# A change to a kernel

A Trainium2 kernel in Tile for eight cores. Each change is traced through the code before it is run; then its result is given, and at the end why.

## The inputs

From the reference program:

~~~python
kernel_name = 'mk_seq_preln_d1_jaxref_r8_fae5c9'
_drawn_inputs = setup_float32
def setup_float32(seed: int=0):
    np.random.seed(seed)
    _w = jnp.asarray
    def _L0_attn_setup():
        import math
        import jax, jax.numpy as jnp
        import numpy as np
        B, T, D = (2, 256, 256)
        H = 16
        HD = D // H
        key = jax.random.key(0)
        k1, k2, k3 = jax.random.split(key, 3)
        x = jax.random.normal(k1, (B, T, D), dtype=jnp.float32)
        w_attn = jax.random.normal(k2, (D, 3 * D), dtype=jnp.float32) * (1.0 / math.sqrt(D))
        w_proj = jax.random.normal(k3, (D, D), dtype=jnp.float32) * (1.0 / math.sqrt(D))
        return {'x': x, 'w_attn': w_attn, 'w_proj': w_proj}
    _L0_attn_in = _L0_attn_setup()
    def _L0_ffn_setup():
        import jax, jax.numpy as jnp
        import numpy as np
        from jax import lax
        H = 256
        I = 128
        E = 32
        K = 4
        SH_I = 256
        EPS = 1e-06
        def _rmsnorm(x, w, eps=EPS):
            var = jnp.mean(jnp.square(x.astype(jnp.float32)), axis=-1, keepdims=True)
            return (x * lax.rsqrt(var + eps)).astype(x.dtype) * w
        key = jax.random.key(0)
        ks = jax.random.split(key, 8)
        s = lambda d: 1.0 / np.sqrt(d)
        return {'x': jax.random.normal(ks[0], (2, 256, H), jnp.float32), 'norm_w': jnp.ones((H,), jnp.float32), 'router_w': jax.random.normal(ks[1], (E, H), jnp.float32) * s(H), 'w1': jax.random.normal(ks[2], (E, H, 2 * I), jnp.float32) * s(H), 'w2': jax.random.normal(ks[3], (E, I, H), jnp.float32) * s(I), 'sg': jax.random.normal(ks[4], (H, SH_I), jnp.float32) * s(H), 'su': jax.random.normal(ks[5], (H, SH_I), jnp.float32) * s(H), 'sd': jax.random.normal(ks[6], (SH_I, H), jnp.float32) * s(SH_I)}
    _L0_ffn_in = _L0_ffn_setup()
    _d = {'L0_attn_x': _L0_attn_in['x'], 'L0_attn_w_attn': _L0_attn_in['w_attn'], 'L0_attn_w_proj': _L0_attn_in['w_proj'], 'L0_ffn_norm_w': _L0_ffn_in['norm_w'], 'L0_ffn_router_w': _L0_ffn_in['router_w'], 'L0_ffn_w1': _L0_ffn_in['w1'], 'L0_ffn_w2': _L0_ffn_in['w2'], 'L0_ffn_sg': _L0_ffn_in['sg'], 'L0_ffn_su': _L0_ffn_in['su'], 'L0_ffn_sd': _L0_ffn_in['sd']}
    _x0 = _d['L0_attn_x']
    _d['L0_attn_x'] = jax.random.normal(jax.random.fold_in(jax.random.key(0), 1), (1, 1024, 256), dtype=_x0.dtype)
    del _x0
    return _d
def setup_float32(seed=0):
    import zlib
    import numpy as np
    out = dict(_drawn_inputs(seed))
    spreads = {'L0_ffn_norm_w': (1.0, 0.2)}
    factors = {}
    for name, (base, spread) in spreads.items():
        noise = np.random.default_rng([zlib.crc32(name.encode()), seed]).standard_normal(out[name].shape)
        drawn = base * np.exp(spread * noise) if base else spread * noise
        out[name] = jnp.asarray(drawn.astype(out[name].dtype))
    for name, factor in factors.items():
        out[name] = (out[name] * factor).astype(out[name].dtype)
    return out
def setup_inputs():
    return {k: jnp.asarray(v).astype(jnp.bfloat16) for k, v in setup_float32(0).items()}
~~~

## The kernel

This version passes the check below.

~~~python
from concourse import mybir
import concourse.bass as bass
ACT = mybir.ActivationFunctionType
ALU = mybir.AluOpType
BF = mybir.dt.bfloat16
F32 = mybir.dt.float32
G8 = [list(range(8))]
E = 32
def input_shard_spec():
    return {"L0_attn_x": (None, ("core_a", "core_b", "hbm"), None)}
def kernel(tc, ins, outs):
    nc = tc.nc
    x, wat, wpr = ins["L0_attn_x"], ins["L0_attn_w_attn"], ins["L0_attn_w_proj"]
    out = outs[0]
    PE, DVE, POOL, SP = mybir.EngineType.PE, mybir.EngineType.DVE, mybir.EngineType.Pool, mybir.EngineType.SP
    ACTE = mybir.EngineType.Activation
    from contextlib import ExitStack
    with ExitStack() as es:
        cst = es.enter_context(tc.sbuf_pool(name="cst", bufs=1))
        wk = es.enter_context(tc.sbuf_pool(name="wk", bufs=1))
        rot = es.enter_context(tc.sbuf_pool(name="rot", bufs=3))
        pbig = es.enter_context(tc.psum_pool(name="pbig", bufs=2))
        pms = es.enter_context(tc.psum_pool(name="pms", bufs=1))
        pacc = es.enter_context(tc.psum_pool(name="pacc", bufs=1))
        es.enter_context(tc.manual_schedule(engines={PE, DVE, POOL, ACTE, SP}))
        xs = cst.tile([128, 256], BF, name="xs")
        nc.sync.dma_start(out=xs[:], in_=x[0])
        watt = cst.tile([128, 2, 768], BF, name="watt")
        nc.scalar.dma_start(out=watt[:], in_=wat[:, :].rearrange("(k p) c -> p k c", p=128))
        rws = cst.tile([E, 256], BF, name="rws")
        nc.sync.dma_start(out=rws[:], in_=ins["L0_ffn_router_w"][:, :])
        nw = cst.tile([128, 2], BF, name="nw")
        nc.sync.dma_start(out=nw[:], in_=ins["L0_ffn_norm_w"][:].rearrange("(k p) -> p k", p=128))
        wpro = cst.tile([128, 2, 256], BF, name="wpro")
        nc.sync.dma_start(out=wpro[:], in_=wpr[:, :].rearrange("(k p) c -> p k c", p=128))
        wd = []
        def wload(o, i, after=None):
            d = nc.sync.dma_start(out=o, in_=i)
            if after is None and len(wd) >= 11:
                after = wd[-4]
            if after is not None:
                tc.add_manual_dep(d.ins, after.ins.name, mybir.DependencyInfo(
                    mybir.DependencyClass.Sync, mybir.DependencyReason.DATA), reason="pace")
            wd.append(d)
        w1 = cst.tile([128, E + 2, 2, 256], BF, name="w1")
        w2 = cst.tile([128, E + 2, 256], BF, name="w2")
        sg = ins["L0_ffn_sg"][:, :].rearrange("(k p) (s c) -> p s k c", p=128, s=2)
        su = ins["L0_ffn_su"][:, :].rearrange("(k p) (s c) -> p s k c", p=128, s=2)
        for s in range(2):
            wload(w1[:, s, :, 0:128], sg[:, s])
            wload(w1[:, s, :, 128:256], su[:, s])
        w1v = ins["L0_ffn_w1"][:, :, :].rearrange("e (k p) c -> p e k c", p=128)
        w2v = ins["L0_ffn_w2"][:, :, :].rearrange("e p c -> p e c")
        wload(w1[:, 2:4], w1v[:, 0:2])
        wload(w2[:, 0:2, :], ins["L0_ffn_sd"][:, :].rearrange("(s p) c -> p s c", p=128))
        wload(w1[:, 4:6], w1v[:, 2:4])
        wsrc = cst.tile([128, 512], BF, name="wsrc")
        nc.vector.memset(wsrc[:], 0.0)
        wps = pacc.tile([128, 512], F32, name="wps", tag="macc")
        def warm_pe(n):
            for _ in range(n):
                nc.tensor.matmul(wps[:], wsrc[:, 0:128], wsrc[:], start=True, stop=True)
        warm_pe(8)
        ident = cst.tile([128, 128], BF, name="ident")
        nc.gpsimd.memset(ident[:], 0.0)
        nc.gpsimd.affine_select(out=ident[:], in_=ident[:], pattern=[[-1, 128]], compare_op=ALU.not_equal,
                                fill=1.0, base=0, channel_multiplier=1)
        mhalf = cst.tile([128, 1], F32, name="mhalf")
        nc.gpsimd.memset(mhalf[:], -0.5)
        cmask = cst.tile([128, 128], BF, name="cmask")
        nc.gpsimd.memset(cmask[:], 3e38)
        nc.gpsimd.affine_select(out=cmask[:], in_=cmask[:], pattern=[[1, 128]], compare_op=ALU.is_ge,
                                fill=0.0, base=0, channel_multiplier=-1)
        vaug = wk.tile([128, 8, 2, 17], BF, name="vaug")
        nc.vector.memset(vaug[:], 1.0)
        qka = wk.tile([64, 2, 8, 128], BF, name="qka")
        nc.vector.memset(qka[0:33, 1].bitcast(F32), 1.0019378662109375)
        nc.vector.memset(qka[0:33, 0], 0.0)
        warm = cst.tile([1, 1], F32, name="warm")
        nc.scalar.activation(warm[:], mhalf[0:1, :], ACT.Exp)
        def tile_on(sl, shape, dt, name):
            return wk.tile([128] + shape, dt, name=name)[sl]
        def ln_stats(src, sl, nm, mul=1.0, eps=1e-5):
            st = tile_on(sl, [6], F32, f"st{nm}")
            nc.vector.bn_stats(st, src)
            mv = tile_on(sl, [2], F32, f"mv{nm}")
            nc.vector.bn_aggr(mv, st)
            ve = tile_on(sl, [1], F32, f"ve{nm}")
            nc.vector.tensor_scalar(ve, mv[:, 1:2], mul, eps, ALU.mult, ALU.add)
            r = tile_on(sl, [1], F32, f"r{nm}")
            nc.gpsimd.tensor_tensor(r, ve, mhalf[sl, :], ALU.pow)
            return mv, r
        mv0, r0 = ln_stats(xs[:], slice(0, 128), "0")
        chunks = [(0, 4), (4, 8)]
        xrx = wk.tile([128, 256], BF, name="xrx")
        yr = [wk.tile([128, 2, 8, 16], BF, name=f"yr{ci}") for ci in range(2)]
        oc = [wk.tile([128, qb - qa, 256], BF, name=f"oc{ci}") for ci, (qa, qb) in enumerate(chunks)]
        cc = es.enter_context(tc.collective(
            replica_groups=G8, shared_outs=[qka[:], vaug[:], xrx[:]] + [t[:] for t in yr] + [t[:] for t in oc], sems=7))
        sqk, sv, sx, sy0, sy1, so0, so1 = cc.sems
        sy, so = (sy0, sy1), (so0, so1)
        inc = cc.remote_dma_broadcast_einops(xrx[:], xs[:], remote_sem=sx, rearrange="R (S i) d -> S (R i) d",
                                             sizes=dict(S=8))
        cc.wait_inc(sx, inc, acquire=[xrx[:]])
        xn = wk.tile([128, 256], BF, name="xn")
        nc.vector.tensor_scalar(xn[:], xs[:], mv0[:, 0:1], r0[:, 0:1], ALU.subtract, ALU.mult)
        xnT = wk.tile([128, 2, 128], BF, name="xnT")
        tp = pms.tile([128, 2, 128], BF, name="tp", tag="ms")
        for k in range(2):
            nc.tensor.transpose(tp[:, k, :], xn[:, k * 128:(k + 1) * 128], ident[:])
        nc.vector.tensor_copy(xnT[:], tp[:])
        qkp = [pbig.tile([128, 2, 128], F32, name=f"qkp{g}", tag="big") for g in range(2)]
        vp = pms.tile([128, 256], F32, name="vp", tag="gb")
        for g in range(2):
            for s in range(2):
                c0 = s * 256 + g * 128
                for k in range(2):
                    nc.tensor.matmul(qkp[g][:, s, :], watt[:, k, c0:c0 + 128], xnT[:, k, :], start=k == 0, stop=k == 1)
        for k in range(2):
            nc.tensor.matmul(vp[:], xnT[:, k, :], watt[:, k, 512:768], start=k == 0, stop=k == 1)
        qk = [wk.tile([128, 2, 128], BF, name=f"qk{g}") for g in range(2)]
        nc.vector.tensor_copy(qk[0][:], qkp[0][:])
        nc.scalar.copy(qk[1][:], qkp[1][:])
        vs = wk.tile([128, 256], BF, name="vs")
        evac = nc.vector.tensor_copy(vs[:], vp[:])
        wload(w2[:, 2:4], w2v[:, 0:2], after=evac)
        wload(w2[:, 4:6], w2v[:, 2:4])
        for b in range(4, E, 2):
            wload(w1[:, 2 + b:4 + b], w1v[:, b:b + 2])
            if b % 4 == 2:
                wload(w2[:, b:b + 4], w2v[:, b - 2:b + 2])
        inc = 0
        for g in range(2):
            inc += cc.remote_dma_broadcast_einops(qka[32 * g + 1:32 * g + 17], qk[g][:], remote_sem=sqk,
                                                  rearrange="R (S p) a t -> S p a R t")
        cc.wait_inc(sqk, inc, acquire=[qka[:]])
        inc = cc.remote_dma_broadcast_einops(vaug[:, :, :, 0:16], vs[:].rearrange("t (g s d) -> t g s d", g=2, s=8),
                                             remote_sem=sv, rearrange="R t g S d -> S t R g d")
        cc.wait_inc(sv, inc, acquire=[vaug[:]])
        rwT = cst.tile([128, 2, E], BF, name="rwT")
        tpr = pms.tile([128, 2, E], BF, name="tpr", tag="ms")
        for k in range(2):
            nc.tensor.transpose(tpr[:, k, :], rws[:, k * 128:(k + 1) * 128], ident[0:E, 0:E])
        nc.vector.tensor_copy(rwT[:], tpr[:])
        yps = {}
        def scores(ci, kb):
            qa, qb = chunks[ci]
            q0 = max(qa, kb)
            N = (qb - q0) * 128
            sp = pbig.tile([128, 2, 512], F32, name="sp", tag="big")
            for h in range(2):
                r = slice(32 * h, 32 * h + 17)
                nc.tensor.matmul(sp[:, h, 0:N], qka[r, 1, kb, :], qka[r, 0, q0:qb, :], start=True, stop=True)
            pt = rot.tile([128, 2, 512], BF, name="pt", tag="pt", bufs=4)
            nc.scalar.activation(pt[:, :, 0:N], sp[:, :, 0:N], ACT.Exp, scale=0.25)
            return pt
        def mask(ci, kb, pt):
            if kb >= chunks[ci][0]:
                nc.vector.tensor_tensor(pt[:, :, 0:128], pt[:, :, 0:128],
                                        cmask[:].unsqueeze(1).broadcast_to([128, 2, 128]), ALU.min)
        def values(ci, kb, pt):
            qa, qb = chunks[ci]
            q0 = max(qa, kb)
            if kb == 0:
                yps[ci] = pacc.tile([128, qb - qa, 2, 17], F32, name=f"yps{ci}", tag="yacc")
            for qt in range(q0, qb):
                for h in range(2):
                    nc.tensor.matmul(yps[ci][:, qt - qa, h, :], pt[:, h, (qt - q0) * 128:(qt - q0 + 1) * 128],
                                     vaug[:, kb, h, :], start=kb == 0 and qt == qa and h == 0, stop=kb == qt,
                                     skip_group_check=True)
        def yout(ci):
            qa, qb = chunks[ci]
            nq = qb - qa
            rec = wk.tile([128, nq, 2, 1], F32, name=f"rec{ci}")
            nc.vector.reciprocal(rec[:], yps[ci][:, :, :, 16:17])
            y = wk.tile([128, nq, 2, 16], BF, name=f"y{ci}")
            nc.vector.tensor_tensor(y[:], yps[ci][:, :, :, 0:16], rec[:].broadcast_to([128, nq, 2, 16]), ALU.mult)
            inc = 0
            for g in range(2):
                inc += cc.remote_dma_broadcast_einops(yr[ci][16 * qa:16 * qb, g], y[:, :, g, :], remote_sem=sy[ci],
                                                      rearrange="R (S i) q d -> S (q i) R d", sizes=dict(S=8))
            cc.wait_inc(sy[ci], inc, acquire=[yr[ci][:]])
        units = [(ci, kb) for ci, (qa, qb) in enumerate(chunks) for kb in range(qb)]
        st = [dict(), dict()]
        def pre(ci):
            c = st[ci]
            qa, qb = chunks[ci]
            T = (qb - qa) * 16
            sl = slice(16 * qa, 16 * qb)
            idt = ident[sl, sl]
            yT = wk.tile([128, 2, T], BF, name=f"yT{ci}")
            tp = pms.tile([128, 2, T], BF, name="tpy", tag="ms")
            for g in range(2):
                nc.tensor.transpose(tp[:, g, :], yr[ci][sl, g], idt)
            yield "T1"
            nc.vector.tensor_copy(yT[:], tp[:])
            yield "T1c"
            pp = pms.tile([128, 256], F32, name="pp", tag="ms")[sl]
            for g in range(2):
                nc.tensor.matmul(pp, yT[:, g, :], wpro[:, g, :], start=g == 0, stop=g == 1)
            x1 = tile_on(sl, [256], F32, f"x1{ci}")
            yield "T2"
            nc.vector.tensor_tensor(x1, pp, xrx[sl], ALU.add)
            s6 = tile_on(sl, [6], F32, f"s6{ci}")
            nc.vector.bn_stats(s6, x1)
            yield "x1"
            mv = tile_on(sl, [2], F32, f"mvc{ci}")
            nc.vector.bn_aggr(mv, s6)
            ve2 = tile_on(sl, [2], F32, f"ve2{ci}")
            r2 = tile_on(sl, [2], F32, f"r2{ci}")
            nc.vector.tensor_scalar(ve2[:, 0:1], mv[:, 1:2], 1.0 + 1e-6, 1e-11, ALU.mult, ALU.add)
            nc.gpsimd.tensor_tensor(r2[:, 0:1], ve2[:, 0:1], mhalf[sl, :], ALU.pow)
            nc.vector.tensor_scalar(ve2[:, 1:2], mv[:, 1:2], 1e-5, None, ALU.add)
            nc.gpsimd.tensor_tensor(r2[:, 1:2], ve2[:, 1:2], mhalf[sl, :], ALU.pow)
            yield "stats"
            h0 = tile_on(sl, [256], BF, f"h0{ci}")
            nc.vector.tensor_scalar(h0, x1, mv[:, 0:1], r2[:, 0:1], ALU.subtract, ALU.mult)
            yield "h0"
            tph = pms.tile([128, 2, T], BF, name="tph", tag="ms")
            for k in range(2):
                nc.tensor.transpose(tph[:, k, :], h0[:, k * 128:(k + 1) * 128], idt)
            yield "T3"
            hT = c["hT"] = wk.tile([128, 2, T], BF, name=f"hT{ci}")
            nc.vector.tensor_tensor(hT[:], tph[:], nw[:].unsqueeze(2).broadcast_to([128, 2, T]), ALU.mult)
            yield "hT"
            lp = pms.tile([128, E], F32, name="lp", tag="ms")[sl]
            for k in range(2):
                nc.tensor.matmul(lp, hT[:, k, :], rwT[:, k, :], start=k == 0, stop=k == 1)
            yield "router"
            top = tile_on(sl, [8], F32, f"top{ci}")
            nc.vector.max(top, lp)
            nm = tile_on(sl, [1], F32, f"nm{ci}")
            nc.vector.tensor_scalar(nm, top[:, 0:1], -1.0, None, ALU.mult)
            ex = tile_on(sl, [E], F32, f"ex{ci}")
            nc.scalar.activation(ex, lp, ACT.Exp, bias=nm[:, 0:1])
            yield "ex"
            gs = tile_on(sl, [1], F32, f"gs{ci}")
            gm = tile_on(sl, [E], F32, f"gm{ci}")
            nc.vector.scalar_tensor_tensor(gm, lp, top[:, 3:4], ex, ALU.is_ge, ALU.mult, accum_out=gs)
            gr = tile_on(sl, [1], F32, f"gr{ci}")
            nc.vector.reciprocal(gr, gs)
            gt = tile_on(sl, [E], BF, f"gt{ci}")
            nc.vector.tensor_scalar(gt, gm, gr[:, 0:1], 0.5, ALU.mult, ALU.mult)
            yield "gt"
            tg = pms.tile([E, T], BF, name="tg", tag="ms")
            nc.tensor.transpose(tg[:], gt, idt)
            yield "T5"
            gT = c["gT"] = wk.tile([E, T], BF, name=f"gT{ci}")
            nc.vector.tensor_copy(gT[:], tg[:])
            yield "gT"
            res = c["res"] = tile_on(sl, [256], F32, f"res{ci}")
            nc.gpsimd.tensor_scalar(res, x1, mv[:, 0:1], r2[:, 1:2], ALU.subtract, ALU.mult)
            nc.gpsimd.tensor_tensor(res, res, x1, ALU.add)
            yield "res"
        GE = 8
        groups = [(0, 2)] + [(e, min(GE, E + 2 - e)) for e in range(2, E + 2, GE)]
        bufs = {}
        def moe_up(g):
            ci, gi = seq[g]
            e, n = groups[gi]
            gu = pbig.tile([128, 2, GE, 64], F32, name="gu", tag="big")
            bufs[g] = dict(gu=gu)
            for s in range(2):
                for j in range(n):
                    for k in range(2):
                        nc.tensor.matmul(gu[:, s, j, :], w1[:, e + j, k, s * 128:(s + 1) * 128], st[ci]["hT"][:, k, :],
                                         start=k == 0, stop=k == 1)
        def moe_tanh(g):
            n, b = groups[seq[g][1]][1], bufs[g]
            b["th"] = rot.tile([128, GE, 64], BF, name="th", tag="th")
            nc.scalar.activation(b["th"][:, 0:n], b["gu"][:, 0, 0:n], ACT.Tanh, scale=0.5)
            b["u"] = rot.tile([128, GE, 64], BF, name="u", tag="u")
            nc.scalar.copy(b["u"][:, 0:n], b["gu"][:, 1, 0:n])
        def moe_silu(g):
            n, b = groups[seq[g][1]][1], bufs[g]
            b["a"] = rot.tile([128, GE, 64], BF, name="a", tag="a")
            nc.vector.scalar_tensor_tensor(b["a"][:, 0:n], b["th"][:, 0:n], 1.0, b["gu"][:, 0, 0:n], ALU.add, ALU.mult)
        def moe_gates(g):
            ci, gi = seq[g]
            e, n = groups[gi]
            b = bufs[g]
            gb = b["gb"] = pms.tile([128, GE, 64], F32, name="gb", tag="gb")
            for j in range(n):
                nc.tensor.matmul(gb[:, j, :], ident[0:E, e - 2 + j:e - 1 + j].broadcast_to([E, 128]), st[ci]["gT"][:],
                                 start=True, stop=True)
        def moe_gcopy(g):
            n, b = groups[seq[g][1]][1], bufs[g]
            b["gbs"] = rot.tile([128, GE, 64], BF, name="gbs", tag="gbs")
            nc.scalar.copy(b["gbs"][:, 0:n], b["gb"][:, 0:n])
        def moe_mul(g):
            gi = seq[g][1]
            n, b = groups[gi][1], bufs[g]
            a, u = b["a"][:, 0:n], b["u"][:, 0:n]
            if gi == 0:
                nc.vector.scalar_tensor_tensor(a, a, 0.5, u, ALU.mult, ALU.mult)
            else:
                nc.vector.tensor_tensor(a, a, u, ALU.mult)
                nc.vector.tensor_tensor(a, a, b["gbs"][:, 0:n], ALU.mult)
        def moe_down(g):
            ci, gi = seq[g]
            a = bufs[g]["a"]
            c = st[ci]
            e, n = groups[gi]
            if gi == 0:
                c["yacc"] = pacc.tile([128, 2, 64], F32, name=f"yacc{ci}", tag="macc")
            for j in range(n):
                for d in range(2):
                    nc.tensor.matmul(c["yacc"][:, d, :], w2[:, e + j, d * 128:(d + 1) * 128], a[:, j, :],
                                     start=e + j == 0 and d == 0, stop=e + j == E + 1, skip_group_check=True)
        def fin(ci):
            c = st[ci]
            qa, qb = chunks[ci]
            nq = qb - qa
            T = nq * 16
            sl = slice(16 * qa, 16 * qb)
            yT2 = wk.tile([128, 2, T], BF, name=f"yT2{ci}")
            nc.vector.tensor_copy(yT2[:], c["yacc"][:])
            tpo = pms.tile([128, 256], BF, name="tpo", tag="ms")[sl]
            for d in range(2):
                nc.tensor.transpose(tpo[:, d * 128:(d + 1) * 128], yT2[:, d, :], ident[:])
            o = tile_on(sl, [256], BF, f"o{ci}")
            nc.vector.tensor_tensor(o, tpo, c["res"], ALU.add)
            inc = cc.remote_dma_broadcast_einops(oc[ci][:], o, remote_sem=so[ci],
                                                 repeat="R (q i) d -> S (R i) q d", sizes=dict(q=nq))
            cc.wait_inc(so[ci], inc, acquire=[oc[ci][:]])
            nc.sync.dma_start(out=out[0, qa * 128:qb * 128, :].rearrange("(q p) d -> p q d", p=128), in_=oc[ci][:])
        ng = len(groups)
        seq = [(ci, gi) for ci in range(2) for gi in range(ng)]
        moe_ops = dict(u=moe_up, t=moe_tanh, s=moe_silu, g=moe_gates, c=moe_gcopy, m=moe_mul, d=moe_down)
        pts = {}
        preA = pre(0)
        preB = pre(1)
        def run(words):
            for w in words.split():
                if w[0] in "SMV" and w[1] in "AB" and w[2:].isdigit():
                    u = ("AB".index(w[1]), int(w[2:]))
                    if w[0] == "S":
                        pts[u] = scores(*u)
                    elif w[0] == "M":
                        mask(*u, pts[u])
                    else:
                        values(*u, pts.pop(u))
                elif w == "yA":
                    yout(0)
                elif w == "yB":
                    yout(1)
                elif w[:2] in ("a:", "b:"):
                    got = next(preA if w[0] == "a" else preB)
                    assert got == w[2:], (got, w)
                elif w[:2] == "fi":
                    fin("AB".index(w[3]))
                elif w[:1] in moe_ops and w[1:].isdigit():
                    moe_ops[w[:1]](int(w[1:]))
                else:
                    assert w[:4] == "warm", w
                    warm_pe(int(w[4:]))
        run("""SA0 SA1 MA0 MA1 SA2 VA0 MA2 SA3 VA1 MA3 SB0 VA2 VA3 yA SB1 SB2 VB0 SB3 VB1 a:T1 a:T1c SB4 a:T2 VB2 a:x1
               SB5 VB3 a:stats MB4 SB6 VB4 MB5 SB7 VB5 MB6 VB6 a:h0 a:T3 MB7 a:hT VB7 a:router u0 yB a:ex t0 u1 t1
               s0 a:gt m0 a:T5 a:gT g1 c1 s1 a:res m1 u2 t2 s2 b:T1 b:T1c d0 g2 c2 m2 b:T2 b:x1
               u3 t3 d1 s3 b:stats g3 c3 m3 b:h0 u4 t4 d2 b:T3 b:hT s4 g4 c4 b:router b:ex m4 b:gt
               d3 u5 t5 s5 m5 b:T5 b:gT u6 t6 s6 d4 finA g6 c6 m6 b:res
               u7 t7 s7 d5 g7 c7 m7 u8 t8 s8 d6 g8 c8 m8 u9 t9 s9 d7 g9 c9 m9 d8 d9
               finB""")
~~~

## The check

Each version is built for the chip and then run in the instruction-level simulator with its race detector on. The run must end, and the outputs must be finite and agree with the reference within bounds. A version can fail by a data race, a semaphore race, a deadlock, NaN or inf, wrong values, a read of memory that it has not written, or a refusal by the build. The simulator fills memory that was never written with NaN and refuses most reads of bytes that still belong to an earlier tile. Tile gives a tile its slot at its first write; tiles of one tag take their slots in the order in which the code first writes them, while other ready work may be reordered; a deadlock over slots is found when the kernel is built. The race detector takes semaphore waits and drains, with what follows from them, as order. Queue order serves between TensorE's matmuls and transposes, except in the row-tile case below; on another engine it does not order a compute instruction's write after an earlier compute instruction's read, whatever the distance. It also counts as data races, when nothing orders them, two engines on one PSUM bank and 32-partition quadrant, reads included; two matmuls from different row tiles of one tiling mode into one bank and quadrant; and two Pool instructions in which different Q7 cores both read or both write the same 16 partitions, the cores being counted from each operand's start partition. A wait on an engine's compute instruction covers its earlier compute instructions. Most reads of SBUF or PSUM bytes last written under another tensor's name are refused, padding included.

## Change 1, to the kernel above

~~~diff
--- before.py
+++ after.py
@@ -71,6 +71,12 @@
         nc.gpsimd.memset(cmask[:], 3e38)
         nc.gpsimd.affine_select(out=cmask[:], in_=cmask[:], pattern=[[1, 128]], compare_op=ALU.is_ge,
                                 fill=0.0, base=0, channel_multiplier=-1)
+        hsel = cst.tile([128, 8], BF, name="hsel")
+        nc.gpsimd.memset(hsel[:], 1.0)
+        nc.gpsimd.affine_select(out=hsel[:], in_=hsel[:], pattern=[[-16, 8]], compare_op=ALU.is_ge,
+                                fill=0.0, base=0, channel_multiplier=1)
+        nc.gpsimd.affine_select(out=hsel[:], in_=hsel[:], pattern=[[16, 8]], compare_op=ALU.is_ge,
+                                fill=0.0, base=15, channel_multiplier=-1)
         vaug = wk.tile([128, 8, 2, 17], BF, name="vaug")
         nc.vector.memset(vaug[:], 1.0)
         qka = wk.tile([64, 2, 8, 128], BF, name="qka")
@@ -93,11 +99,12 @@
         mv0, r0 = ln_stats(xs[:], slice(0, 128), "0")
         chunks = [(0, 4), (4, 8)]
         xrx = wk.tile([128, 256], BF, name="xrx")
+        nrx = wk.tile([128, 8], BF, name="nrx")
         yr = [wk.tile([128, 2, 8, 16], BF, name=f"yr{ci}") for ci in range(2)]
         oc = [wk.tile([128, qb - qa, 256], BF, name=f"oc{ci}") for ci, (qa, qb) in enumerate(chunks)]
         cc = es.enter_context(tc.collective(
-            replica_groups=G8, shared_outs=[qka[:], vaug[:], xrx[:]] + [t[:] for t in yr] + [t[:] for t in oc], sems=7))
-        sqk, sv, sx, sy0, sy1, so0, so1 = cc.sems
+            replica_groups=G8, shared_outs=[qka[:], vaug[:], xrx[:], nrx[:]] + [t[:] for t in yr] + [t[:] for t in oc], sems=8))
+        sqk, sv, sx, sy0, sy1, so0, so1, sf = cc.sems
         sy, so = (sy0, sy1), (so0, so1)
         inc = cc.remote_dma_broadcast_einops(xrx[:], xs[:], remote_sem=sx, rearrange="R (S i) d -> S (R i) d",
                                              sizes=dict(S=8))
@@ -137,49 +144,129 @@
         inc = cc.remote_dma_broadcast_einops(vaug[:, :, :, 0:16], vs[:].rearrange("t (g s d) -> t g s d", g=2, s=8),
                                              remote_sem=sv, rearrange="R t g S d -> S t R g d")
         cc.wait_inc(sv, inc, acquire=[vaug[:]])
+        nps = pms.tile([128, 2, 2, 8], F32, name="nps", tag="ms")
+        sq = wk.tile([128, 2, 2, 128], BF, name="sq")
+        for g in range(2):
+            nc.vector.tensor_tensor(sq[:, g], qk[g][:], qk[g][:], ALU.mult)
+            for a in range(2):
+                nc.tensor.matmul(nps[:, g, a, :], sq[:, g, a, :], hsel[:], start=True, stop=True)
+        nmax = wk.tile([128, 1], BF, name="nmax")
+        nc.vector.tensor_reduce(nmax[:], nps[:], mybir.AxisListType.XYZ, ALU.max)
+        inc = cc.remote_dma_broadcast_einops(nrx[:].rearrange("p (r f) -> p r f", f=1), nmax[:], remote_sem=sf,
+                                             repeat="R p f -> S p R f")
+        cc.wait_inc(sf, inc, acquire=[nrx[:]])
         rwT = cst.tile([128, 2, E], BF, name="rwT")
         tpr = pms.tile([128, 2, E], BF, name="tpr", tag="ms")
         for k in range(2):
             nc.tensor.transpose(tpr[:, k, :], rws[:, k * 128:(k + 1) * 128], ident[0:E, 0:E])
         nc.vector.tensor_copy(rwT[:], tpr[:])
         yps = {}
+        sps, allpt, ran, exped, masked, summed = {}, {}, [], set(), set(), set()
         def scores(ci, kb):
+            u = (ci, kb)
             qa, qb = chunks[ci]
             q0 = max(qa, kb)
             N = (qb - q0) * 128
-            sp = pbig.tile([128, 2, 512], F32, name="sp", tag="big")
+            sp = sps[u] = pbig.tile([128, 2, 512], F32, name="sp", tag="big")
             for h in range(2):
                 r = slice(32 * h, 32 * h + 17)
                 nc.tensor.matmul(sp[:, h, 0:N], qka[r, 1, kb, :], qka[r, 0, q0:qb, :], start=True, stop=True)
-            pt = rot.tile([128, 2, 512], BF, name="pt", tag="pt", bufs=4)
-            nc.scalar.activation(pt[:, :, 0:N], sp[:, :, 0:N], ACT.Exp, scale=0.25)
-            return pt
-        def mask(ci, kb, pt):
+            ran.append(u)
+        def exps(ci, kb):
+            u = (ci, kb)
+            qa, qb = chunks[ci]
+            N = (qb - max(qa, kb)) * 128
+            if u not in allpt:
+                allpt[u] = rot.tile([128, 2, 512], BF, name="pt", tag="pt", bufs=8)
+            nc.scalar.activation(allpt[u][:, :, 0:N], sps[u][:, :, 0:N], ACT.Exp, scale=0.25)
+            exped.add(u)
+        def mask(ci, kb):
+            u = (ci, kb)
             if kb >= chunks[ci][0]:
-                nc.vector.tensor_tensor(pt[:, :, 0:128], pt[:, :, 0:128],
+                nc.vector.tensor_tensor(allpt[u][:, :, 0:128], allpt[u][:, :, 0:128],
                                         cmask[:].unsqueeze(1).broadcast_to([128, 2, 128]), ALU.min)
-        def values(ci, kb, pt):
+            masked.add(u)
+        def values(ci, kb):
+            u = (ci, kb)
             qa, qb = chunks[ci]
             q0 = max(qa, kb)
-            if kb == 0:
+            if ci not in yps:
                 yps[ci] = pacc.tile([128, qb - qa, 2, 17], F32, name=f"yps{ci}", tag="yacc")
             for qt in range(q0, qb):
                 for h in range(2):
-                    nc.tensor.matmul(yps[ci][:, qt - qa, h, :], pt[:, h, (qt - q0) * 128:(qt - q0 + 1) * 128],
+                    nc.tensor.matmul(yps[ci][:, qt - qa, h, :], allpt[u][:, h, (qt - q0) * 128:(qt - q0 + 1) * 128],
                                      vaug[:, kb, h, :], start=kb == 0 and qt == qa and h == 0, stop=kb == qt,
                                      skip_group_check=True)
+            summed.add(u)
+        ys = {}
         def yout(ci):
             qa, qb = chunks[ci]
             nq = qb - qa
             rec = wk.tile([128, nq, 2, 1], F32, name=f"rec{ci}")
             nc.vector.reciprocal(rec[:], yps[ci][:, :, :, 16:17])
-            y = wk.tile([128, nq, 2, 16], BF, name=f"y{ci}")
+            y = ys[ci] = wk.tile([128, nq, 2, 16], BF, name=f"y{ci}")
             nc.vector.tensor_tensor(y[:], yps[ci][:, :, :, 0:16], rec[:].broadcast_to([128, nq, 2, 16]), ALU.mult)
+        def ysend(ci):
+            qa, qb = chunks[ci]
+            y = ys[ci]
             inc = 0
             for g in range(2):
                 inc += cc.remote_dma_broadcast_einops(yr[ci][16 * qa:16 * qb, g], y[:, :, g, :], remote_sem=sy[ci],
                                                       rearrange="R (S i) q d -> S (q i) R d", sizes=dict(S=8))
             cc.wait_inc(sy[ci], inc, acquire=[yr[ci][:]])
+        def guard(step):
+            if step == 3:
+                red = gd["red"] = wk.tile([128, 1], BF, name="red")
+                nc.vector.tensor_reduce(red[:], nrx[:], mybir.AxisListType.X, ALU.max)
+            elif step == 4:
+                rps = gd["rps"] = pms.tile([1, 128], F32, name="rps", tag="ms")
+                nc.tensor.matmul(rps[:], gd["red"][:], ident[:], start=True, stop=True)
+            elif step == 5:
+                m1 = wk.tile([1, 1], F32, name="m1")
+                nc.vector.tensor_reduce(m1[:], gd["rps"][:], mybir.AxisListType.X, ALU.max)
+                fl = gd["fl"] = wk.tile([1, 1], mybir.dt.int32, name="fl")
+                nc.vector.tensor_scalar(fl[:], m1[:], 280.0, None, ALU.is_gt)
+            elif step == 6:
+                gd["rv"] = nc.values_load(gd["fl"][:], engines=[PE, DVE, POOL, ACTE])
+            else:
+                with tc.If(gd["rv"] > 0):
+                    shift()
+                    for u in list(ran):
+                        scores(*u)
+                        exps(*u)
+                        if u in masked:
+                            mask(*u)
+                        if u in summed:
+                            values(*u)
+        def shift():
+            qmask = wk.tile([128, 128], F32, name="qmask")
+            nc.gpsimd.memset(qmask[:], 3e38)
+            nc.gpsimd.affine_select(out=qmask[:], in_=qmask[:], pattern=[[-1, 128]], compare_op=ALU.is_ge,
+                                    fill=-1e30, base=0, channel_multiplier=1)
+            mx = wk.tile([128, 16], F32, name="mx")
+            for h in range(2):
+                r = slice(32 * h, 32 * h + 17)
+                for qt in range(8):
+                    sp = pbig.tile([128, 2, 512], F32, name="sp", tag="big")
+                    n = qt + 1
+                    for b in range(0, n, 4):
+                        w = min(4, n - b)
+                        nc.tensor.matmul(sp[:, b // 4, 0:w * 128], qka[r, 0, qt, :], qka[r, 1, b:b + w, :],
+                                         start=True, stop=True)
+                    d = sp[:, qt // 4, (qt % 4) * 128:(qt % 4 + 1) * 128]
+                    nc.vector.tensor_tensor(d, d, qmask[:], ALU.min)
+                    nc.vector.tensor_reduce(mx[:, 8 * h + qt:8 * h + qt + 1], sp[:].rearrange("p a b -> p (a b)")[:, 0:n * 128],
+                                            mybir.AxisListType.X, ALU.max)
+            nmx = wk.tile([128, 16], BF, name="nmx")
+            nc.vector.tensor_scalar(nmx[:], mx[:], -1.0, None, ALU.mult)
+            for h in range(2):
+                sp = pbig.tile([128, 2, 512], F32, name="sp", tag="big")
+                for qt in range(8):
+                    nc.tensor.matmul(sp[32 * h:32 * h + 1, qt // 4, (qt % 4) * 128:(qt % 4 + 1) * 128],
+                                     nmx[:, 8 * h + qt:8 * h + qt + 1], ident[:], start=True, stop=True)
+                nc.vector.tensor_copy(qka[32 * h:32 * h + 1, 0, :, :],
+                                      sp[32 * h:32 * h + 1].rearrange("p a (b t) -> p (a b) t", t=128))
+        gd = {}
         units = [(ci, kb) for ci, (qa, qb) in enumerate(chunks) for kb in range(qb)]
         st = [dict(), dict()]
         def pre(ci):
@@ -201,18 +288,18 @@
             x1 = tile_on(sl, [256], F32, f"x1{ci}")
             yield "T2"
             nc.vector.tensor_tensor(x1, pp, xrx[sl], ALU.add)
+            yield "x1"
             s6 = tile_on(sl, [6], F32, f"s6{ci}")
             nc.vector.bn_stats(s6, x1)
-            yield "x1"
+            yield "bn"
             mv = tile_on(sl, [2], F32, f"mvc{ci}")
             nc.vector.bn_aggr(mv, s6)
             ve2 = tile_on(sl, [2], F32, f"ve2{ci}")
             r2 = tile_on(sl, [2], F32, f"r2{ci}")
             nc.vector.tensor_scalar(ve2[:, 0:1], mv[:, 1:2], 1.0 + 1e-6, 1e-11, ALU.mult, ALU.add)
+            yield "ag"
             nc.gpsimd.tensor_tensor(r2[:, 0:1], ve2[:, 0:1], mhalf[sl, :], ALU.pow)
-            nc.vector.tensor_scalar(ve2[:, 1:2], mv[:, 1:2], 1e-5, None, ALU.add)
-            nc.gpsimd.tensor_tensor(r2[:, 1:2], ve2[:, 1:2], mhalf[sl, :], ALU.pow)
-            yield "stats"
+            yield "pw"
             h0 = tile_on(sl, [256], BF, f"h0{ci}")
             nc.vector.tensor_scalar(h0, x1, mv[:, 0:1], r2[:, 0:1], ALU.subtract, ALU.mult)
             yield "h0"
@@ -226,11 +313,12 @@
             lp = pms.tile([128, E], F32, name="lp", tag="ms")[sl]
             for k in range(2):
                 nc.tensor.matmul(lp, hT[:, k, :], rwT[:, k, :], start=k == 0, stop=k == 1)
-            yield "router"
+            yield "rt"
             top = tile_on(sl, [8], F32, f"top{ci}")
             nc.vector.max(top, lp)
             nm = tile_on(sl, [1], F32, f"nm{ci}")
             nc.vector.tensor_scalar(nm, top[:, 0:1], -1.0, None, ALU.mult)
+            yield "tp"
             ex = tile_on(sl, [E], F32, f"ex{ci}")
             nc.scalar.activation(ex, lp, ACT.Exp, bias=nm[:, 0:1])
             yield "ex"
@@ -248,10 +336,12 @@
             gT = c["gT"] = wk.tile([E, T], BF, name=f"gT{ci}")
             nc.vector.tensor_copy(gT[:], tg[:])
             yield "gT"
+            nc.gpsimd.tensor_scalar(ve2[:, 1:2], mv[:, 1:2], 1e-5, None, ALU.add)
+            nc.gpsimd.tensor_tensor(r2[:, 1:2], ve2[:, 1:2], mhalf[sl, :], ALU.pow)
             res = c["res"] = tile_on(sl, [256], F32, f"res{ci}")
             nc.gpsimd.tensor_scalar(res, x1, mv[:, 0:1], r2[:, 1:2], ALU.subtract, ALU.mult)
             nc.gpsimd.tensor_tensor(res, res, x1, ALU.add)
-            yield "res"
+            yield "rs"
         GE = 8
         groups = [(0, 2)] + [(e, min(GE, E + 2 - e)) for e in range(2, E + 2, GE)]
         bufs = {}
@@ -267,13 +357,15 @@
                                          start=k == 0, stop=k == 1)
         def moe_tanh(g):
             n, b = groups[seq[g][1]][1], bufs[g]
-            b["th"] = rot.tile([128, GE, 64], BF, name="th", tag="th")
+            b["th"] = rot.tile([128, GE, 64], BF, name="th", tag="th", bufs=4)
             nc.scalar.activation(b["th"][:, 0:n], b["gu"][:, 0, 0:n], ACT.Tanh, scale=0.5)
-            b["u"] = rot.tile([128, GE, 64], BF, name="u", tag="u")
+        def moe_u(g):
+            n, b = groups[seq[g][1]][1], bufs[g]
+            b["u"] = rot.tile([128, GE, 64], BF, name="u", tag="u", bufs=4)
             nc.scalar.copy(b["u"][:, 0:n], b["gu"][:, 1, 0:n])
         def moe_silu(g):
             n, b = groups[seq[g][1]][1], bufs[g]
-            b["a"] = rot.tile([128, GE, 64], BF, name="a", tag="a")
+            b["a"] = rot.tile([128, GE, 64], BF, name="a", tag="a", bufs=4)
             nc.vector.scalar_tensor_tensor(b["a"][:, 0:n], b["th"][:, 0:n], 1.0, b["gu"][:, 0, 0:n], ALU.add, ALU.mult)
         def moe_gates(g):
             ci, gi = seq[g]
@@ -285,7 +377,7 @@
                                  start=True, stop=True)
         def moe_gcopy(g):
             n, b = groups[seq[g][1]][1], bufs[g]
-            b["gbs"] = rot.tile([128, GE, 64], BF, name="gbs", tag="gbs")
+            b["gbs"] = rot.tile([128, GE, 64], BF, name="gbs", tag="gbs", bufs=4)
             nc.scalar.copy(b["gbs"][:, 0:n], b["gb"][:, 0:n])
         def moe_mul(g):
             gi = seq[g][1]
@@ -295,7 +387,10 @@
                 nc.vector.scalar_tensor_tensor(a, a, 0.5, u, ALU.mult, ALU.mult)
             else:
                 nc.vector.tensor_tensor(a, a, u, ALU.mult)
-                nc.vector.tensor_tensor(a, a, b["gbs"][:, 0:n], ALU.mult)
+        def moe_gmul(g):
+            n, b = groups[seq[g][1]][1], bufs[g]
+            a = b["a"][:, 0:n]
+            nc.vector.tensor_tensor(a, a, b["gbs"][:, 0:n], ALU.mult)
         def moe_down(g):
             ci, gi = seq[g]
             a = bufs[g]["a"]
@@ -315,49 +410,45 @@
             sl = slice(16 * qa, 16 * qb)
             yT2 = wk.tile([128, 2, T], BF, name=f"yT2{ci}")
             nc.vector.tensor_copy(yT2[:], c["yacc"][:])
+            yield "f1"
             tpo = pms.tile([128, 256], BF, name="tpo", tag="ms")[sl]
             for d in range(2):
                 nc.tensor.transpose(tpo[:, d * 128:(d + 1) * 128], yT2[:, d, :], ident[:])
+            yield "f2"
             o = tile_on(sl, [256], BF, f"o{ci}")
             nc.vector.tensor_tensor(o, tpo, c["res"], ALU.add)
+            yield "f3"
             inc = cc.remote_dma_broadcast_einops(oc[ci][:], o, remote_sem=so[ci],
                                                  repeat="R (q i) d -> S (R i) q d", sizes=dict(q=nq))
             cc.wait_inc(so[ci], inc, acquire=[oc[ci][:]])
             nc.sync.dma_start(out=out[0, qa * 128:qb * 128, :].rearrange("(q p) d -> p q d", p=128), in_=oc[ci][:])
+            yield "f4"
         ng = len(groups)
         seq = [(ci, gi) for ci in range(2) for gi in range(ng)]
-        moe_ops = dict(u=moe_up, t=moe_tanh, s=moe_silu, g=moe_gates, c=moe_gcopy, m=moe_mul, d=moe_down)
-        pts = {}
-        preA = pre(0)
-        preB = pre(1)
+        unit_ops = dict(S=scores, E=exps, M=mask, V=values)
+        chunk_ops = dict(n=yout, x=ysend)
+        moe_ops = dict(u=moe_up, t=moe_tanh, v=moe_u, s=moe_silu, g=moe_gates, c=moe_gcopy, m=moe_mul, q=moe_gmul,
+                       d=moe_down)
+        chains = {"a": pre(0), "b": pre(1), "A": fin(0), "B": fin(1)}
         def run(words):
             for w in words.split():
-                if w[0] in "SMV" and w[1] in "AB" and w[2:].isdigit():
-                    u = ("AB".index(w[1]), int(w[2:]))
-                    if w[0] == "S":
-                        pts[u] = scores(*u)
-                    elif w[0] == "M":
-                        mask(*u, pts[u])
-                    else:
-                        values(*u, pts.pop(u))
-                elif w == "yA":
-                    yout(0)
-                elif w == "yB":
-                    yout(1)
-                elif w[:2] in ("a:", "b:"):
-                    got = next(preA if w[0] == "a" else preB)
+                if ":" in w:
+                    got = next(chains[w[0]])
                     assert got == w[2:], (got, w)
-                elif w[:2] == "fi":
-                    fin("AB".index(w[3]))
-                elif w[:1] in moe_ops and w[1:].isdigit():
-                    moe_ops[w[:1]](int(w[1:]))
+                elif w[0] == "G":
+                    guard(int(w[1:]))
+                elif w[0] == "W":
+                    warm_pe(int(w[1:]))
+                elif w[0] in unit_ops:
+                    unit_ops[w[0]]("AB".index(w[1]), int(w[2:]))
+                elif w[0] in chunk_ops:
+                    chunk_ops[w[0]]("AB".index(w[1]))
                 else:
-                    assert w[:4] == "warm", w
-                    warm_pe(int(w[4:]))
-        run("""SA0 SA1 MA0 MA1 SA2 VA0 MA2 SA3 VA1 MA3 SB0 VA2 VA3 yA SB1 SB2 VB0 SB3 VB1 a:T1 a:T1c SB4 a:T2 VB2 a:x1
-               SB5 VB3 a:stats MB4 SB6 VB4 MB5 SB7 VB5 MB6 VB6 a:h0 a:T3 MB7 a:hT VB7 a:router u0 yB a:ex t0 u1 t1
-               s0 a:gt m0 a:T5 a:gT g1 c1 s1 a:res m1 u2 t2 s2 b:T1 b:T1c d0 g2 c2 m2 b:T2 b:x1
-               u3 t3 d1 s3 b:stats g3 c3 m3 b:h0 u4 t4 d2 b:T3 b:hT s4 g4 c4 b:router b:ex m4 b:gt
-               d3 u5 t5 s5 m5 b:T5 b:gT u6 t6 s6 d4 finA g6 c6 m6 b:res
-               u7 t7 s7 d5 g7 c7 m7 u8 t8 s8 d6 g8 c8 m8 u9 t9 s9 d7 g9 c9 m9 d8 d9
-               finB""")
+                    moe_ops[w[0]](int(w[1:]))
+        run("""SA0 SA1 EA0 G3 G4 EA1 SA2 MA0 G5 G6 VA0 EA2 SA3 MA1 VA1 EA3 MA2 SB0 MA3 SB1 EB0 VA2 VA3 EB1 G7 nA
+               SB2 xA VB0 EB2 SB3 VB1 EB3 SB4 VB2 a:T1 EB4 SB5 a:T1c VB3 a:T2 EB5 MB4 SB6 a:x1 VB4 EB6 SB7 MB5 a:bn
+               VB5 EB7 MB6 MB7 VB6 a:ag VB7 nB a:pw xB a:h0 a:T3 a:hT a:rt u0 a:tp u1 a:ex t0 a:gt v0 s0 m0 b:T1 u2
+               t1 b:T1c v1 s1 m1 b:T2 t2 u3 b:x1 v2 s2 b:bn a:T5 m2 d0 t3 b:ag a:gT u4 v3 b:pw s3 a:rs b:h0 g1 t4
+               m3 b:T3 b:hT c1 s4 b:rt u5 v4 g2 b:tp u6 c2 q1 m4 b:ex t5 b:gt v5 g3 t6 d1 q2 c3 b:T5 d2 b:gT s5 v6
+               b:rs q3 u7 s6 m5 m6 u8 t7 v7 g4 t8 d3 c4 s7 v8 g6 q4 u9 c6 m7 q6 d4 t9 g7 v9 A:f1 s8 d5 c7 d6 s9 g8
+               A:f2 q7 c8 m8 d7 m9 g9 q8 A:f3 c9 d8 A:f4 q9 d9 B:f1 B:f2 B:f3 B:f4""")
~~~

### Trace

1. Hunks in order.
 - Constants: `hsel` [128,8] BF, Pool memset and two affine_selects.
 - Collective: `nrx` [128,8] BF joins `shared_outs`; `sems` goes from 7 to 8, with `sf` last.
 - After the vaug send: PSUM `nps` (tag "ms"), `sq`, `nmax`, and a broadcast into `nrx` on `sf`.
 - Attention: scores split into S and E; `pt` bufs 4→8; yout split into n and x; `guard` and `shift` with a `tc.If`.
 - `pre`: labels split; the second variance term moves to Pool in "rs".
 - MoE: `moe_u` and `moe_gmul` split out; th, u, a, gbs get bufs=4.
 - `fin` becomes a generator; the run list is rewritten.

2. `hsel`. The first select keeps p-16j>=0, the second 15-p+16j>=0, so column j is one on rows 16j..16j+15. For j=0 that is rows 0..15, for j=3 rows 48..63, for j=7 rows 112..127. Every operand starts at partition 0, so each Q7 core rewrites its own rows. The in-place chain closes there.

3. Is `nps` legal? `qk[g][:, s, :]` has 8 heads by 16 channels on partitions and tokens along the free dimension. `sq[:, g, a, :]` as lhsT is K=128, M=128 and `hsel` gives N=8, so the output is [128 tokens, 8]. The tile takes 2*2*8*4 = 128 B of one bank. Each of the four matmuls has start=True; the Trainium skill's PSUM page says that clears bits and not data, and none of the four accumulates, so earlier columns survive. `nmax` reduces all three free axes, and all 32 columns are written. The bf16 outputs of `nmax` and `red` are maxima, not sums, so nothing accumulates at low precision.

4. `nrx`: who writes it? Source rank R sends [128,1] to column R of `p r f` on every destination; eight ranks fill eight columns. `cc.wait_inc(sf, inc, acquire=[nrx[:]])` precedes the `red` read. `sf` has no other user, and the eight names match `sems=8`. No increment of another transfer can meet this wait.

5. Guard arithmetic. `red` [128,1] as lhsT with `ident` gives `rps` [1,128] on partition 0; `m1` is its maximum; `fl` is int32 from is_gt 280. xn is normalized and w_attn is scaled by 1/16, so each q or k entry has variance near 1 and a head's squared norm centres near 16. Even the tail over 1024 tokens stays far below 280, so `fl` is 0. Below 280, |q·k|*0.25 is at most about 70, and exp(70) is about 2.5e30, finite in bf16 and fp32. The unshifted path gives the same numbers as before.

6. The If still has to build. At G7 `ran` holds A0..A3, B0, B1, and `summed` holds A0..A3. Each redo allocates a new `sp`, and its Exp follows at once. Both earlier live `sp` tiles have their Exp ahead of G7 (`EB0 VA2 VA3 EB1 G7`), so "big" is free. `allpt` holds six tiles of eight. `yps[0]` is reused because `ci not in yps` is false; its redo begins with start=True. In `shift`, n=5 gives chunks b=0 (w=4, bank 0) and b=4 (w=1, bank 1), exactly the 640 columns reduced. `d` has one PSUM input. M=1 outputs start at partitions 0 and 32, legal column tiles. All engines used inside are among the four in `values_load`; no DMA is inside. Does a later read use an `sps` entry replaced in the If? E words after G7 are only B2..B7, whose S words also follow. Closed.

7. PSUM slots, tag "big" (2). S words: SA2 follows EA0, SA3 follows EA1, SB0 follows EA2, SB1 follows EA3; SB7 follows EB5. For MoE, u(n+2) must follow t, v and s of n: u2 after s0; u6 after `s4 ... v4`; u7 after s5; u8 after s6; u9 after s7. No slot waits on a later word. Banks: big 2*2, pms 2, pacc 2, making eight.

8. Tag "ms" (1). After `nps` come `tpr` and `rps` (G4, read at G5); then T1/T1c and T2/x1. Router `lp` lives from a:rt to a:gt, and the next ms write is b:T1, after it. a:T5 falls between b:x1 and b:T3, with a:gT before b:T3. b's `lp` lives from b:rt to b:gt, then b:T5/b:gT. A:f2/f3 and B:f2/f3 do not overlap another. Tag "gb": each c precedes the next g, through c8 before g9.

9. Accumulators. VB0 is the first write of `yps1` and follows nA. d5 is the first write of `yacc1` and follows A:f1, which follows d4. A:f3 needs `res`, and a:rs is long done.

10. Rotating SBUF. `a` has four: s4 after d0, s5 after d1, s7 after d3, s8 after d4, s9 after d5. `u`: v4 after m0, v8 after m4, v9 after m5. `gbs` and `th` fit by the same walk. `pt`'s ninth tile, EB4, reuses A0, whose last use is in the If. Space grows by 8 KiB for `pt` and 4 KiB for the four MoE tags: small.

11. Data order: does every q follow its c and m, and every d its q? q1 follows c1 and m1; q4 follows c4 and m4; q6 follows `c6 m7`; q9 follows c9 and m9; d1..d4 and d6..d9 follow their q. d0 and d5 need only m0 and m5, since group 0 is the shared expert. Masks precede values throughout; nB follows VB7, xB follows nB, b:T1 follows xB.

12. Pool change. `ve2[:, 1:2]` is now written by Pool from `mv`, written by DVE in "ag"; the pow then reads it on the same cores. For ci=1 operands all start at 64, so core counting agrees between these neighbours. Its `mhalf` read, by other cores than the full-width r0 pow, comes after r0 → DVE xn → … → `ve2` on a dependency chain. The DVE read of `r2[:, 0:1]` is other bytes.

13. Forecast. No fault was met. The riskiest new access is the `tc.If` redo of `allpt` and `yps[0]`; EB1 ahead of G7, nA after it and a flag of 0 close it. What remains is how the builder treats a conditional amid the collective, which the printed lines do not show.

Verdict before the run: it passes the check (chance of passing: 80 in 100).

### Result

The version passed the check.

## Why change 1 passed

A near version deadlocked:

~~~text
concourse.bass_interp.DeadlockException: Deadlock detected!
Tile a_812 (needed by I-813, InstTensorScalarPtr from kernel.py::368) is waiting for a slot of tag 'a' (without tag= or offset=, a tile's tag is its name) of pool 'rot' (bufs=3); all of that tag's slots are held by a_690, a_735, a_795.
If the tiles on a line above must be live at the same time, raise bufs= for their tag or give some of them another tag.
Core 0, ins I-818, InstTensorTensor from kernel.py::310 deadlocked waiting for instruction I-813, InstTensorScalarPtr from kernel.py::368 to start in instruction I-818
[cut]
~~~

From that version to this one (the hunks that bear on the fault; 2 others are left out):

~~~diff
--- before.py
+++ after.py
@@ -357,13 +358,13 @@
         def moe_tanh(g):
             n, b = groups[seq[g][1]][1], bufs[g]
-            b["th"] = rot.tile([128, GE, 64], BF, name="th", tag="th")
+            b["th"] = rot.tile([128, GE, 64], BF, name="th", tag="th", bufs=4)
             nc.scalar.activation(b["th"][:, 0:n], b["gu"][:, 0, 0:n], ACT.Tanh, scale=0.5)
         def moe_u(g):
             n, b = groups[seq[g][1]][1], bufs[g]
-            b["u"] = rot.tile([128, GE, 64], BF, name="u", tag="u")
+            b["u"] = rot.tile([128, GE, 64], BF, name="u", tag="u", bufs=4)
             nc.scalar.copy(b["u"][:, 0:n], b["gu"][:, 1, 0:n])
         def moe_silu(g):
             n, b = groups[seq[g][1]][1], bufs[g]
-            b["a"] = rot.tile([128, GE, 64], BF, name="a", tag="a")
+            b["a"] = rot.tile([128, GE, 64], BF, name="a", tag="a", bufs=4)
             nc.vector.scalar_tensor_tensor(b["a"][:, 0:n], b["th"][:, 0:n], 1.0, b["gu"][:, 0, 0:n], ALU.add, ALU.mult)
         def moe_gates(g):
@@ -445,9 +446,9 @@
                 else:
                     moe_ops[w[0]](int(w[1:]))
-        run("""SA0 SA1 EA0 G3 G4 EA1 SA2 MA0 G5 G6 VA0 EA2 SA3 MA1 VA1 EA3 MA2 SB0 MA3 SB1 EB0 VA2 VA3 G7 nA EB1
-               SB2 xA VB0 EB2 SB3 VB1 EB3 SB4 a:T1 VB2 a:T1c EB4 SB5 a:T2 VB3 EB5 MB4 SB6 a:x1 VB4 EB6 SB7 MB5 a:bn
-               VB5 EB7 MB6 MB7 VB6 a:ag VB7 nB a:pw xB a:h0 a:T3 a:hT u0 u1 t0 v0 s0 m0 b:T1 u2 t1 b:T1c v1 s1 m1
-               b:T2 t2 u3 b:x1 v2 s2 b:bn m2 a:rt d0 t3 b:ag a:tp v3 u4 b:pw s3 a:ex b:h0 t4 a:gt v4 s4 b:T3 b:hT
-               m3 u5 m4 u6 t5 v5 s5 m5 a:T5 u7 t6 a:gT a:rs v6 s6 g1 m6 t7 b:rt u8 b:tp c1 s7 b:ex g2 t8 q1 u9 b:gt
-               c2 v7 q2 g3 d1 s8 c3 d2 t9 q3 g4 v8 m7 b:T5 d3 b:gT s9 c4 b:rs v9 g6 q4 m8 d4 c6 m9 g7 q6 A:f1 c7 d5
-               d6 q7 g8 d7 c8 A:f2 g9 q8 A:f3 d8 c9 A:f4 q9 d9 B:f1 B:f2 B:f3 B:f4""")
+        run("""SA0 SA1 EA0 G3 G4 EA1 SA2 MA0 G5 G6 VA0 EA2 SA3 MA1 VA1 EA3 MA2 SB0 MA3 SB1 EB0 VA2 VA3 EB1 G7 nA
+               SB2 xA VB0 EB2 SB3 VB1 EB3 SB4 VB2 a:T1 EB4 SB5 a:T1c VB3 a:T2 EB5 MB4 SB6 a:x1 VB4 EB6 SB7 MB5 a:bn
+               VB5 EB7 MB6 MB7 VB6 a:ag VB7 nB a:pw xB a:h0 a:T3 a:hT a:rt u0 a:tp u1 a:ex t0 a:gt v0 s0 m0 b:T1 u2
+               t1 b:T1c v1 s1 m1 b:T2 t2 u3 b:x1 v2 s2 b:bn a:T5 m2 d0 t3 b:ag a:gT u4 v3 b:pw s3 a:rs b:h0 g1 t4
+               m3 b:T3 b:hT c1 s4 b:rt u5 v4 g2 b:tp u6 c2 q1 m4 b:ex t5 b:gt v5 g3 t6 d1 q2 c3 b:T5 d2 b:gT s5 v6
+               b:rs q3 u7 s6 m5 m6 u8 t7 v7 g4 t8 d3 c4 s7 v8 g6 q4 u9 c6 m7 q6 d4 t9 g7 v9 A:f1 s8 d5 c7 d6 s9 g8
+               A:f2 q7 c8 m8 d7 m9 g9 q8 A:f3 c9 d8 A:f4 q9 d9 B:f1 B:f2 B:f3 B:f4""")
~~~

The rule comes from the message: when all slots of a tag are held, the next tile's first write waits. An `a` tile is first written at its s word and last read at its d word.

The near version had three `a` slots and the order `s3 a:ex b:h0 t4 a:gt v4 s4`, with `d1` much later. `d0` frees the slot s3 takes, so at s4 the tiles of s1, s2 and s3 hold all three. They are a_690, a_735 and a_795, and a_812 is that of s4: with tiles and instructions numbered in one series, the words from s1 to s4 account for exactly these numbers. That slot opens only at `d1`, which needs `q1`, a Vector instruction issued behind s4. The printed I-818, stuck behind I-813, is the multiply in `b:hT`: the `tph` tile, its two transposes and the `hT` tile take 814 to 817.

In the passing list `s4` still precedes `d1`, so three slots would probably deadlock again (not run). `tag="a", bufs=4` gives s4 the slot that `d0` freed. Four slots with the old order would fail at `s5`, which stood before `d1` (not run). The new list has `d1 q2 c3 b:T5 d2 b:gT s5`, then s6 after d2, s7 after d3, s8 after d4 and s9 after d5. Each reuse waits only on an earlier word.

On a chip. No chip run of this version is shown, and a pass in the simulator leaves that open.

The trace in hindsight. The forecast was right. Step 10 decided it: it walks `a` with four slots and finds s4 after d0, s5 after d1, s7 after d3, s8 after d4 and s9 after d5. The unlisted s6 also holds, since d2 precedes s5. Step 11's order of q before d supports it. 

Step 13 left open how the builder treats a conditional beside the collective, a doubt about unprinted behaviour. The pass settles that this one builds. By step 5's arithmetic the flag is 0, so the arm's redo itself was probably not run. Step 13 ranked the redo riskiest; the near run shows the `a` slots were the tighter place.

To carry over. When a software-pipelined order moves first writes ahead of last reads, walk each rotating tag and check that every first write beyond its slot count follows the last read of the tile it replaces, recounting both the slot count and the order.
